# A change to a kernel

A Trainium2 kernel in Tile for eight cores. Each change is traced through the code before it is run; then its result is given, and at the end why.

## The inputs

From the reference program:

~~~python
kernel_name = 'mk_vit_tower_d1_tok_img768_r4_48a25b'
~~~

The reference program's inputs, by name, type and shape, before any split over the cores:

~~~text
x: bfloat16 [64, 3, 96, 96]
L0_tok_conv_w: bfloat16 [192, 3, 16, 16]
L0_tok_conv_b: bfloat16 [192]
L0_tok_pos_table: bfloat16 [1024, 192]
L0_attn_Wq: bfloat16 [192, 192]
L0_attn_Wk: bfloat16 [192, 192]
L0_attn_bk: bfloat16 [192]
L0_attn_Wv: bfloat16 [192, 192]
L0_attn_bv: bfloat16 [192]
L0_attn_gq: bfloat16 [192]
L0_attn_gk: bfloat16 [192]
L0_attn_Wo: bfloat16 [192, 192]
L0_attn_bo: bfloat16 [192]
L0_ffn_Ws: bfloat16 [192, 9]
L0_ffn_bs: bfloat16 [9]
L0_ffn_W1: bfloat16 [9, 192, 768]
L0_ffn_b1: bfloat16 [9, 768]
L0_ffn_W2: bfloat16 [9, 768, 192]
L0_ffn_b2: bfloat16 [9, 192]
~~~

## The kernel

This version passes the check below.

~~~python
import numpy as np
import concourse.bass as bass
import concourse.tile as tile
from concourse import mybir
from concourse.masks import make_identity
from concourse.libnrt import PhysicalAddress, get_dma_mask_from_physical, logical_to_physical_core_id
BF = mybir.dt.bfloat16
F32 = mybir.dt.float32
F16 = mybir.dt.float16
I16 = mybir.dt.int16
I32 = mybir.dt.int32
ACT = mybir.ActivationFunctionType
ALU = mybir.AluOpType
AX = mybir.AxisListType
NE = 9
C = 32
NO = 8
ND = 3
NB = 8 + NO
NS = NB * C
def input_shard_spec():
    return {"x": (("core_a", "core_b", "hbm"), None, None, None)}
def _pos_rows():
    b = np.arange(1.0 / 32, 1.0, 1.0 / 32, dtype=np.float32)
    f = np.arange(0.0, 1.0 - 1e-06, 1.0 / 6, dtype=np.float32)
    r = np.searchsorted(b, f, side="right")
    return [int(v) for v in r]
def kernel(tc, ins, outs):
    nc = tc.nc
    out = outs[0][:]
    ins = {k: v[:] for k, v in ins.items()}
    V, S, G, T = nc.vector, nc.scalar, nc.gpsimd, nc.tensor
    x = ins["x"]
    pr = _pos_rows()
    with (
        tc.sbuf_pool(name="const", bufs=1) as cp,
        tc.sbuf_pool(name="work", bufs=1) as wp,
        tc.psum_pool(name="ps", bufs=5) as pp,
    ):
        with tc.manual_schedule(engines={mybir.EngineType.PE, mybir.EngineType.Activation, mybir.EngineType.DVE, mybir.EngineType.Pool}):
            ident = cp.tile([128, 128], BF, name="ident")
            make_identity(nc, ident[:])
            ones = cp.tile([96, 128], BF, name="ones")
            V.memset(ones[:], 1.0)
            eps = cp.tile([128, 1], F32, name="eps")
            V.memset(eps[:], 1e-5)
            zer = cp.tile([128, 256], BF, name="zer")
            V.memset(zer[:], 0.0)
            made = [0]
            def at(i, n=1):
                made[0] += 1
                return pp.tile([128, 512 * n], F32, name="bk", tag="k%d" % made[0], bufs=1, offset=2048 * i)
            hb = [at(0), at(1)]
            wb = at(4)
            def bank(dt=F32, i=None):
                if i is None:
                    turn[0] = (turn[0] + 1) % 5
                    i = [2, 3, 5, 6, 7][turn[0]]
                b = at(i)[:]
                return b if dt == F32 else b.bitcast(dt)
            turn = [0]
            def warm(n, first=False):
                for i in range(n):
                    T.matmul(wb[:, 0:256], zer[:, 0:128], zer[:], start=(first and i == 0), stop=False, skip_group_check=True)
            T.matmul(hb[1][:, 256:512], zer[:, 0:128], zer[:], start=True, stop=False, skip_group_check=True)
            T.matmul(hb[0][:, 256:512], zer[:, 0:128], zer[:], start=True, stop=False, skip_group_check=True)
            def warm_h(n):
                for i in range(n):
                    T.matmul(hb[0][0:96, 384:512], zer[:, 0:96], zer[:, 0:128], start=False, stop=False,
                             skip_group_check=True)
            X = wp.tile([96, 3, 8, 96], BF, name="X")
            def load_x(c, q):
                q.dma_start(out=X[:, c].rearrange("g p w -> g (p w)"),
                            in_=x[:, c].rearrange("b (g p) w -> g b (p w)", p=8))
            cw = wp.tile([96, 2, 768], BF, name="cw")
            load_x(0, nc.sync)
            load_x(1, nc.scalar)
            cws = ins["L0_tok_conv_w"].rearrange("(a p) c h w -> p a (c h w)", a=2)
            nc.sync.dma_start(out=cw[:, :, 0:384], in_=cws[:, :, 0:384])
            load_x(2, nc.sync)
            nc.sync.dma_start(out=cw[:, :, 384:768], in_=cws[:, :, 384:768])
            S.preload_act_table_set("natural_log_exp_and_others")
            wnat = wp.tile([96, 4, 2, 194], BF, name="wnat")
            V.memset(wnat[:, 0, :, 192:193], 0.0)
            gq = cp.tile([96, 2], BF, name="gq")
            gk = cp.tile([96, 2], BF, name="gk")
            def load_w(wi, q):
                q.dma_start(out=wnat[:, wi, :, 0:192],
                            in_=ins["L0_attn_W" + "qkvo"[wi]].rearrange("(a p) d -> p a d", a=2))
            def load_b(wi, q):
                q.dma_start(out=wnat[:, wi, :, 192], in_=ins["L0_attn_b" + "qkvo"[wi]].rearrange("(a p) -> p a", a=2))
            posb = cp.tile([96, 192], BF, name="posb")
            V.memset(posb[:], 0.0)
            pt = ins["L0_tok_pos_table"]
            with nc.allow_non_contiguous_dma(reason="small"):
                load_w(0, nc.sync)
                load_w(1, nc.sync)
                load_b(1, nc.sync)
                load_w(2, nc.sync)
                load_w(3, nc.sync)
                load_b(2, nc.sync)
                load_b(3, nc.sync)
                nc.sync.dma_start(out=gq[:], in_=ins["L0_attn_gq"].rearrange("(a p) -> p a", a=2))
                nc.sync.dma_start(out=gk[:], in_=ins["L0_attn_gk"].rearrange("(a p) -> p a", a=2))
            s1, s2 = pr[1] - pr[0], pr[3] - pr[0]
            assert pr == [pr[0] + s1 * (i % 3) + s2 * (i // 3) for i in range(6)]
            for i in range(6):
                src = bass.AP(tensor=pt.tensor, offset=pt.offset + (pr[i] * 32 + pr[0]) * 192,
                              ap=[[s2 * 192, 2], [s1 * 192, 3], [1, 192]])
                G.dma_start(out=posb[6 * i : 6 * i + 6, :], in_=src)
            G.dma_start(out=posb[36:37, :], in_=ins["L0_tok_conv_b"].unsqueeze(0))
            w1t = [cp.tile([105, NE, 2, 768], BF, name="w1"), cp.tile([105, NO, 2, 768], BF, name="w1o")]
            w2t = [cp.tile([128, NE, 3, 2, 192], BF, name="w2"), cp.tile([128, NO, 3, 2, 192], BF, name="w2o")]
            b2c = cp.tile([96, 192], BF, name="b2c")
            for e0, e1 in ((0, 1), (1, 3), (3, 6), (6, 9)):
                if e0 == 1:
                    for g, ne in ((0, NE), (1, NO)):
                        nc.sync.dma_start(out=w1t[g][96:105, :, 0, :],
                                          in_=ins["L0_ffn_b1"].unsqueeze(1).to_broadcast([NE, ne, 768]))
                    nc.sync.dma_start(out=b2c[:], in_=ins["L0_ffn_b2"][0:1].to_broadcast([96, 192]))
                nc.sync.dma_start(
                    out=w1t[0][0:96, e0:e1].rearrange("p e a f -> p (e a) f"),
                    in_=ins["L0_ffn_W1"][e0:e1].rearrange("e (a p) f -> p (e a) f", a=2))
                nc.sync.dma_start(
                    out=w2t[0][:, e0:e1].rearrange("p e j r d -> p (e j) (r d)"),
                    in_=ins["L0_ffn_W2"][e0:e1].rearrange("e (j p r) d -> p (e j) (r d)", j=3, r=2))
            ws = cp.tile([97, 2, NE], BF, name="ws")
            with nc.allow_non_contiguous_dma(reason="small"):
                G.dma_start(out=ws[0:96], in_=ins["L0_ffn_Ws"].rearrange("(a p) e -> p a e", a=2))
            G.dma_start(out=ws[96:97, 0, :], in_=ins["L0_ffn_bs"].unsqueeze(0))
            b2s = cp.tile([128, 2, 192], BF, name="b2s")
            for i in range(4):
                nc.sync.dma_start(out=b2s[32 * i : 32 * i + 32],
                                  in_=ins["L0_ffn_b2"][1 + i : 9 : 4].unsqueeze(0).to_broadcast([32, 2, 192]))
            b2o = cp.tile([128, 2, 192], BF, name="b2o")
            oneh = cp.tile([96, 8, 36], BF, name="oneh")
            V.memset(oneh[:], 1.0)
            V.tensor_copy(oneh[0:36], ident[0:36, 0:36].unsqueeze(1).to_broadcast([36, 8, 36]))
            identf = cp.tile([96, 96], F16, name="identf")
            V.tensor_copy(identf[:], ident[0:96, 0:96])
            cen = cp.tile([96, 2, 192], BF, name="cen")
            V.memset(cen[:], -1.0)
            for o in range(2):
                V.tensor_scalar(cen[:, o, 96 * o : 96 * o + 96], ident[0:96, 0:96], 192.0, -1.0,
                                op0=ALU.mult, op1=ALU.add)
            xT = wp.tile([97, 2, 320], BF, name="xT")
            keo = wp.tile([96, 2, 2, 320], BF, name="keo")
            sqk = wp.tile([96, 2, 320], BF, name="sqk")
            oT = wp.tile([97, 2, 288], BF, name="oT")
            x2T = wp.tile([97, 3, 2, 96], BF, name="x2T")
            ve = wp.tile([128, 4, 2, 12, 16], BF, name="ve")
            bm = cp.tile([96, 6], F32, name="bm")
            G.memset(bm[:], 1.0)
            G.affine_select(out=bm[:], in_=bm[:], pattern=[[-16, 6]], compare_op=ALU.is_ge,
                            fill=0.0, base=0, channel_multiplier=1)
            G.affine_select(out=bm[:], in_=bm[:], pattern=[[16, 6]], compare_op=ALU.is_ge,
                            fill=0.0, base=15, channel_multiplier=-1)
            pm = cp.tile([96, 2], F32, name="pm")
            G.tensor_tensor(pm[:], bm[:, 0:2], bm[:, 2:4], ALU.add)
            G.tensor_tensor(pm[:], pm[:], bm[:, 4:6], ALU.add)
            V.memset(xT[:, :, 288:320], 0.0)
            pmb = pm[:].unsqueeze(2).to_broadcast([96, 2, 288])
            V.memset(keo[:, :, :, 288:320], 0.0)
            V.memset(sqk[:, :, 288:320], 0.0)
            G.memset(ve[:], 0.0)
            G.memset(xT[96:97, 1, 0:288], 1.0)
            G.memset(oT[96:97, 1, :], 1.0)
            G.memset(x2T[96:97, :, 0, :], 1.0)
            gg = cp.tile([96, 2], F32, name="gg")
            G.tensor_tensor(gg[:], gq[:], gk[:], ALU.mult)
            G.tensor_scalar(gg[:], gg[:], 0.25, None, op0=ALU.mult)
            U = cp.tile([96, 96], BF, name="U")
            G.memset(U[:], 1.0)
            G.affine_select(out=U[:], in_=U[:], pattern=[[1, 96]], compare_op=ALU.is_gt, fill=0.0,
                            base=0, channel_multiplier=-1)
            desc = cp.tile([96, NE], F32, name="desc")
            G.iota(desc[:], pattern=[[-1, NE]], base=16, channel_multiplier=0, allow_small_or_imprecise_dtypes=True)
            Arow = cp.tile([96, 7, 9], BF, name="Arow")
            G.memset(Arow[:], 0.0)
            G.iota(Arow[0:1, 4:7], pattern=[[0, 3], [C, NE]], base=-C, channel_multiplier=0,
                   allow_small_or_imprecise_dtypes=True)
            G.memset(Arow[0:1, 4:7, 0:1], 16384.0)
            cD = cp.tile([96, NE], F32, name="cD")
            G.iota(cD[:], pattern=[[-C, NE]], base=8 * C, channel_multiplier=0, allow_small_or_imprecise_dtypes=True)
            G.memset(cD[:, 0:1], 0.0)
            thr = cp.tile([96, NO], F32, name="thr")
            G.iota(thr[:], pattern=[[C, NO]], base=C, channel_multiplier=0, allow_small_or_imprecise_dtypes=True)
            on8 = cp.tile([96, 64], F32, name="on8")
            G.memset(on8[:], 1.0)
            bix = cp.tile([1, NO], F32, name="bix")
            G.iota(bix[:], pattern=[[1, NO]], base=0, channel_multiplier=0, allow_small_or_imprecise_dtypes=True)
            ios = cp.tile([96, NS], I16, name="ios")
            G.iota(ios[:], pattern=[[1, NS]], base=0, channel_multiplier=0)
            ioc = cp.tile([128, 4], F32, name="ioc")
            G.iota(ioc[:], pattern=[[128, 4]], base=0, channel_multiplier=1, allow_small_or_imprecise_dtypes=True)
            inc = wp.tile([96, 88], F32, name="inc")
            G.memset(inc[:], 0.0)
            xk = wp.tile([128, 6, 8, 6, 6], BF, name="xk")
            Xr = wp.tile([96, 3, 6, 8, 16], BF, name="Xr")
            cwT = [cp.tile([128, 3, 192], BF, name="cwT", tag="cwT%d" % i) for i in range(2)]
            pxs = []
            def reorder(c):
                V.tensor_copy(Xr[:, c], X[:, c].rearrange("g p (j q) -> g j p q", q=16))
            def tr(c):
                px = bank(BF)
                pxs.append(px)
                for j in range(6):
                    T.transpose(px[:, j * 96 : j * 96 + 96], Xr[:, c, j].rearrange("g p q -> g (p q)"),
                                ident[0:96, 0:96])
            def cpk(c):
                for ph in range(2):
                    dst = xk[:, 2 * c + ph].rearrange("p b i j -> p j i b")
                    srct = pxs[c][:, 0:576].rearrange("p (j i h b) -> p h j i b", j=6, i=6, h=2)[:, ph]
                    if c == 0:
                        V.tensor_copy(dst, srct)
                    else:
                        S.copy(dst, srct)
            def trc(k2):
                pc = bank(BF)
                for kk in range(3):
                    for a in range(2):
                        k = 3 * k2 + kk
                        T.transpose(pc[:, kk * 192 + a * 96 : kk * 192 + a * 96 + 96],
                                    cw[:, a, k * 128 : k * 128 + 128], ident[0:96, 0:96])
                pcs.append(pc)
            def cpw(k2):
                V.tensor_copy(cwT[k2][:], pcs[k2][:, 0:576].rearrange("p (k h) -> p k h", k=3))
            pcs = []
            warm(9, True)
            reorder(0)
            tr(0)
            reorder(1)
            warm(1)
            tr(1)
            cpk(0)
            cpk(1)
            trc(0)
            reorder(2)
            tr(2)
            cpw(0)
            cpk(2)
            trc(1)
            cpw(1)
            xkf = xk[:].rearrange("p k b i j -> p k (b i j)")
            oneh_f = oneh[:].rearrange("p b t -> p (b t)")
            H = [hb[1][0:96, 0:192], hb[0][0:96, 0:192], hb[0][0:96, 192:384]]
            for k in range(3):
                for t in range(3):
                    T.matmul(H[t], xkf[:, k, t::3], cwT[k // 3][:, k % 3, :], start=(k == 0 and t != 2), stop=False,
                             skip_group_check=True)
            for t in range(3):
                for k in range(3, 6):
                    T.matmul(H[t], xkf[:, k, t::3], cwT[k // 3][:, k % 3, :], start=False, stop=False, skip_group_check=True)
                T.matmul(H[t], oneh_f[:, t::3], posb[:], start=False, stop=False, skip_group_check=True)
            wT = [cp.tile([97, 2, 192], BF, name="wT", tag="wT%d" % i) for i in range(4)]
            pws = []
            for w in range(2):
                p = bank(F32, (2, 5)[w])
                pws.append(p)
                for a in range(2):
                    for o in range(2):
                        T.matmul(p[0:97, a * 192 : a * 192 + 192],
                                 wnat[:, w, o, a * 96 : a * 96 + 97], cen[:, o, :],
                                 start=(a == 0 and o == 0), stop=(o == 1), skip_group_check=True)
            pvo = bank(BF, 3)
            for wi in range(2, 4):
                for a in range(2):
                    for o in range(2):
                        c0 = (wi - 2) * 384 + a * 192 + o * 96
                        T.transpose(pvo[0:97, c0 : c0 + 96],
                                    wnat[:, wi, o, a * 96 : a * 96 + 97], ident[0:96, 0:96])
            warm(6)
            def evac(w):
                S.activation(wT[w][:], pws[w][0:97, 0:384].rearrange("p (a d) -> p a d", a=2), ACT.Copy,
                             scale=1.0 / 192)
            def stats(tag):
                mv = wp.tile([96, 3, 2], F32, name="mv" + tag)
                r = wp.tile([96, 3], F32, name="r" + tag)
                st = [wp.tile([96, 6], F32, name="st" + tag, tag="st%s%d" % (tag, t)) for t in range(3)]
                def rstd(t0, t1):
                    S.activation(r[:, t0:t1], mv[:, t0:t1, 1], ACT.Ln, bias=eps[0:96])
                    S.activation(r[:, t0:t1], r[:, t0:t1], ACT.Exp, scale=-0.5)
                V.bn_stats(st[0][:], H[0])
                V.bn_aggr(mv[:, 0, :], st[0][:])
                rstd(0, 1)
                V.bn_stats(st[1][:], H[1])
                V.bn_stats(st[2][:], H[2])
                for t in range(1, 3):
                    V.bn_aggr(mv[:, t, :], st[t][:])
                    rstd(t, t + 1)
                return mv, r
            mv1, r1 = stats("1")
            xl = wp.tile([96, 3, 192], BF, name="xl")
            evac(0)
            def normalise(t, dst, mv, r, n):
                src = H[t] if n == 0 else H[t].rearrange("p (a d) -> p a d", a=2)
                V.tensor_scalar(dst, src, mv[:, t, 0:1], r[:, t : t + 1], op0=ALU.subtract, op1=ALU.mult)
            for t in range(3):
                normalise(t, xl[:, t, :], mv1, r1, 0)
                px = bank(BF, (6, 7, 6)[t])
                for a in range(2):
                    T.transpose(px[0:96, 96 * a : 96 * a + 96], xl[:, t, a * 96 : a * 96 + 96], ident[0:96, 0:96])
                S.copy(xT[0:96, :, t:288:3], px[0:96, 0:192].rearrange("p (a c) -> p a c", a=2))
                if t == 0:
                    warm(2)
            for t in range(3):
                T.matmul(H[t], ident[0:96, 0:96], xl[:, t, :], start=False, stop=False, skip_group_check=True)
            V.tensor_scalar(wT[1][:], pws[1][0:97, 0:384].rearrange("p (a d) -> p a d", a=2), 1.0 / 192, None,
                            op0=ALU.mult)
            for wi in range(2, 4):
                V.tensor_copy(wT[wi][:],
                              pvo[0:97, (wi - 2) * 384 : (wi - 1) * 384].rearrange("p (a d) -> p a d", a=2))
            sq = wp.tile([96, 2, 288], BF, name="sq")
            rs = [wp.tile([96, 144], F32, name="rs", tag="rs%d" % g) for g in range(2)]
            qn = [wp.tile([96, 2, 144], BF, name="qn", tag="qn%d" % g) for g in range(2)]
            vsb = wp.tile([128, 4, 192], F32, name="vsb")
            rk = wp.tile([128, 4], F32, name="rk")
            bq = [at(7), at(6)]
            b5 = at(5)
            pq = [b[0:96, 0:288] for b in bq]
            pk = [b5[0:96, 0:288], hb[1][0:96, 192:480]]
            pss = at(2)[0:96, 0:288]
            pv01 = at(3)[:, 0:384]
            pv = [pv01[:, 0:192], pv01[:, 192:384], bq[0][:, 288:480], bq[1][:, 288:480]]
            psk = hb[1][:, 480:484]
            def proj(w, a, p, start=True):
                T.matmul(p, wT[w][0:96, 0, a * 96 : a * 96 + 96], xT[0:96, 0, 0:288], start=start, stop=False,
                         skip_group_check=not start)
                T.matmul(p, wT[w][0 : 96 + w, 1, a * 96 : a * 96 + 96], xT[0 : 96 + w, 1, 0:288], start=False, stop=True,
                         skip_group_check=not start)
            def vproj(g):
                for u in range(2):
                    for i in range(2):
                        for a in range(2):
                            c0 = (4 * g + 2 * u + i) * 36
                            kk = 96 + a
                            T.matmul(pv[2 * g + u][64 * i : 64 * i + 64], xT[0:kk, a, c0 : c0 + 64],
                                     wT[2][0:kk, a, :], start=(a == 0), stop=(a == 1))
            def vcopy(g):
                if g == 0:
                    S.copy(vsb[:, 0:2, :], pv01.rearrange("p (b d) -> p b d", b=2))
                else:
                    S.copy(vsb[:, 2, :], pv[2])
                    S.copy(vsb[:, 3, :], pv[3])
            def rms():
                for g in range(2):
                    S.activation(rs[g][:], pss[:, 144 * g : 144 * g + 144], ACT.Ln, bias=eps[0:96], scale=1.0 / 192)
                for g in range(2):
                    S.activation(rs[g][:], rs[g][:], ACT.Exp, scale=-0.5)
            def qnorm(g):
                gs = slice(144 * g, 144 * g + 144)
                for a in range(2):
                    V.scalar_tensor_tensor(out=qn[g][:, a, :], in0=pq[a][:, gs], scalar=gg[:, a : a + 1], in1=rs[g][:],
                                           op0=ALU.mult, op1=ALU.mult)
            for a in range(2):
                proj(0, a, pq[a])
                S.activation(sq[:, a, :], pq[a], ACT.Square)
            proj(1, 0, pk[0])
            for a in range(2):
                T.matmul(pss, ones[0:96, 0:96], sq[:, a, :], start=(a == 0), stop=(a == 1))
            proj(1, 1, pk[1], False)
            vproj(0)
            vproj(1)
            warm_h(6)
            for a in range(2):
                V.tensor_tensor(keo[:, a, :, 0:288], pk[a].unsqueeze(1).to_broadcast([96, 2, 288]), pmb, ALU.mult)
            rms()
            qnorm(0)
            qnorm(1)
            vcopy(0)
            for a in range(2):
                S.activation(sqk[:, a, 0:288], pk[a], ACT.Square)
            def key_rms():
                for p2 in range(4):
                    for i in range(2):
                        for a in range(2):
                            c0 = (2 * p2 + i) * 36
                            T.matmul(psk[64 * i : 64 * i + 64, p2 : p2 + 1], sqk[:, a, c0 : c0 + 64], ones[0:96, 0:1],
                                     start=False, stop=(a == 1), skip_group_check=True)
                vcopy(1)
                S.activation(rk[:], psk, ACT.Ln, bias=eps[:], scale=1.0 / 192)
                S.activation(rk[:], rk[:], ACT.Exp, scale=-0.5)
            E = wp.tile([128, 4, 2, 3, 2, 36], BF, name="E")
            z = wp.tile([128, 4, 12], F32, name="z")
            gb = {}
            def score(g):
                gb[g] = at(2 + 3 * g, 3)[:].rearrange("p (j c) -> p j c", j=3)
                for u in range(2):
                    for a in range(2):
                        for o in range(2):
                            for i in range(2):
                                for jj in range(3):
                                    c0 = (2 * u + i) * 36
                                    d0 = 144 * u + 72 * a + 36 * o
                                    T.matmul(gb[g][64 * i : 64 * i + 64, jj, d0 : d0 + 36],
                                             keo[32 * jj : 32 * jj + 32, a, o, 144 * g + c0 : 144 * g + c0 + 64],
                                             qn[g][32 * jj : 32 * jj + 32, a, c0 : c0 + 36],
                                             start=(u == 0 and a == 0 and o == 0), stop=False, skip_group_check=True)
            def maxes(g):
                nm = wp.tile([128, 3, 8], BF, name="nm", tag="nm%d" % g)
                V.tensor_reduce(nm[:], gb[g][:, :, 0:288].rearrange("p j (h q) -> p j h q", h=8), axis=AX.X, op=ALU.max,
                                negate=True)
                for jj in range(3):
                    T.matmul(gb[g][:, jj, 0:288], ident[:], nm[:, jj, :].unsqueeze(2).to_broadcast([128, 8, 36]),
                             start=False, stop=True, skip_group_check=True)
            def expo(p2):
                g, u = p2 // 2, p2 % 2
                S.activation(E[:, p2].rearrange("p a j o q -> p j a (o q)"),
                             gb[g][:, :, 144 * u : 144 * u + 144].rearrange("p j (a c) -> p j a c", a=2), ACT.Exp,
                             scale=rk[:, p2 : p2 + 1])
            def zsum(p2):
                V.tensor_reduce(z[:, p2], E[:, p2].rearrange("p a j o q -> p (a j o) q"), axis=AX.X, op=ALU.add)
            def values(p2, e):
                vv = ve[:, p2].rearrange("p o h d -> p (o h d)")
                dst = bass.AP(tensor=vv.tensor, offset=vv.offset,
                              ap=[list(vv.ap[0]), [32, 6], [208, 2], [1, 16]])
                e.tensor_tensor(
                    dst, vsb[:, p2, :].rearrange("p (h two d) -> p h two d", two=2, d=16),
                    z[:, p2].rearrange("p (h o) -> p h o", o=2).unsqueeze(3).to_broadcast([128, 6, 2, 16]),
                    ALU.mult)
            def mix(p2):
                for a in range(2):
                    for o in range(2):
                        for jj in range(3):
                            for i in range(2):
                                hp_ = 3 * a + jj
                                T.matmul(po[p2 // 2][i][32 * jj : 32 * jj + 32, a * 144 + p2 * 36 : a * 144 + p2 * 36 + 36],
                                         ve[64 * i : 64 * i + 36, p2, o, 2 * hp_ : 2 * hp_ + 2, :],
                                         E[64 * i : 64 * i + 36, p2, a, jj, o, :],
                                         start=(o == 0), stop=(o == 1))
            def o_copy(g):
                for i in range(2):
                    dst = oT[0:96].rearrange("p a (g two q) -> p a two g q", two=2, q=36)[:, :, i, 2 * g : 2 * g + 2]
                    src = po[g][i][0:96, 0:288].rearrange("p (a g q) -> p a g q", a=2, g=4)[:, :, 2 * g : 2 * g + 2]
                    (V.tensor_copy if g and i == 0 else S.copy)(dst, src)
            score(0)
            key_rms()
            warm_h(4)
            score(1)
            maxes(0)
            warm_h(6)
            maxes(1)
            warm_h(28)
            for p2 in range(4):
                expo(p2)
            zsum(0)
            zsum(1)
            V.reciprocal(z[:, 0:2], z[:, 0:2])
            values(0, G)
            values(1, G)
            zsum(2)
            S.activation(z[:, 2], z[:, 2], ACT.Ln)
            S.activation(z[:, 2], z[:, 2], ACT.Exp, scale=-1.0)
            values(2, G)
            zsum(3)
            V.reciprocal(z[:, 3], z[:, 3])
            values(3, V)
            po = [[at(2), at(3)], [at(5), at(6)]]
            mix(0)
            warm_h(4)
            mix(1)
            o_copy(0)
            warm_h(3)
            mix(2)
            mix(3)
            o_copy(1)
            land = wp.tile([96, 8, 3, 192], BF, name="land")
            hr = wp.tile([128, NB, 6, C], BF, name="hr")
            G.memset(land[:].rearrange("p r t d -> p (r t d)").bitcast(F32), 0.0)
            warm_h(7)
            for t in range(3):
                for a in range(2):
                    T.matmul(H[t], oT[0 : 96 + a, a, t::3], wT[3][0 : 96 + a, a, :], start=False, stop=(a == 1),
                             skip_group_check=True)
            wb = at(4)
            warm(9, True)
            mv2, r2 = stats("2")
            x2a = wp.tile([96, 3, 2, 105], BF, name="x2a")
            def x2_t(t):
                px = bank(BF)
                for a in range(2):
                    T.transpose(px[0:96, 96 * a : 96 * a + 96], x2a[:, t, a, 0:96], ident[0:96, 0:96])
                if t == 0:
                    warm(1)
                (S.copy if t < 1 else V.tensor_copy)(x2T[0:96, t],
                              px[0:96, 0:192].rearrange("p (a c) -> p a c", a=2))
            pl = [hb[1][0:96, 256 : 256 + NE], hb[1][0:96, 272 : 272 + NE], hb[0][0:96, 400 : 400 + NE]]
            pl01 = hb[1][0:96, 256:288].rearrange("p (t e) -> p t e", t=2)[:, :, 0:NE]
            def router(t):
                for a in range(2):
                    kk = 97 - a
                    T.matmul(pl[t], x2T[0:kk, t, a, :], ws[0:kk, a, :],
                             start=(a == 0), stop=(a == 1))
            m = wp.tile([96, 3], F32, name="m")
            wm = wp.tile([96, 3], F32, name="wm")
            w9 = wp.tile([96, 3, NE], F32, name="w9")
            zl = wp.tile([96, 3, NE], F32, name="zl")
            oh = x2a[:, :, 0, 96:105]
            hc = wp.tile([128, 6, 288], BF, name="hc")
            def fsl(f):
                j, r = f // 2, f % 2
                return slice(j * 256 + r, (j + 1) * 256, 2)
            c1 = {}
            def common1(f, lo=0, hi=3):
                if lo == 0:
                    c1[f] = bank()
                p = c1[f]
                for a in range(2):
                    kk = 97 - a
                    T.matmul(p[:, 96 * lo : 96 * hi], w1t[0][0:kk, 0, a, fsl(f)], x2T[0:kk, lo:hi, a, :],
                             start=(a == 0), stop=(a == 1))
                if hi < 3:
                    return
                S.activation(hc[:, f, :], p[:, 0:288], ACT.Gelu)
            normalise(0, x2a[:, 0, :, 0:96], mv2, r2, 1)
            normalise(1, x2a[:, 1, :, 0:96], mv2, r2, 1)
            x2_t(0)
            normalise(2, x2a[:, 2, :, 0:96], mv2, r2, 1)
            x2_t(1)
            router(0)
            common1(0, 0, 1)
            common1(1, 0, 1)
            x2_t(2)
            router(1)
            common1(2, 0, 1)
            common1(3, 0, 1)
            V.tensor_reduce(m[:, 0:2], pl01, axis=AX.X, op=ALU.max)
            common1(0, 1, 2)
            common1(1, 1, 2)
            router(2)
            V.tensor_tensor(zl[:, 0:2], pl01, m[:, 0:2].unsqueeze(2).to_broadcast([96, 2, NE]), ALU.subtract)
            V.tensor_reduce(m[:, 2:3], pl[2], axis=AX.X, op=ALU.max)
            V.scalar_tensor_tensor(out=w9[:, 0:2], in0=zl[:, 0:2], scalar=0.0,
                                   in1=desc[:].unsqueeze(1).to_broadcast([96, 2, NE]), op0=ALU.is_equal, op1=ALU.mult)
            V.scalar_tensor_tensor(out=w9[:, 2], in0=pl[2], scalar=m[:, 2:3], in1=desc[:], op0=ALU.is_equal, op1=ALU.mult)
            V.tensor_reduce(wm[:, 0:2], w9[:, 0:2], axis=AX.X, op=ALU.max)
            V.tensor_reduce(wm[:, 2:3], w9[:, 2], axis=AX.X, op=ALU.max)
            V.tensor_tensor(oh[:, 0:2], w9[:, 0:2], wm[:, 0:2].unsqueeze(2).to_broadcast([96, 2, NE]), ALU.is_equal)
            V.tensor_scalar(oh[:, 2], w9[:, 2], wm[:, 2:3], None, op0=ALU.is_equal)
            dum = wp.tile([96, 1], F32, name="dum")
            S.activation(dum[:], r2[:, 2:3], ACT.Gelu)
            pd = wb[:, 320:383]
            T.matmul(pd[0:96, 0:63], ones[0:96, 0:96], Arow[:].rearrange("p t e -> p (t e)"), start=True, stop=False,
                     skip_group_check=True)
            th = wp.tile([96, 2, 3, NE], F32, name="th")
            pz = wp.tile([96, 3], F32, name="pz")
            c0 = wp.tile([96, 3], F32, name="c0")
            common1(0, 2, 3)
            common1(1, 2, 3)
            common1(2, 1, 3)
            common1(3, 1, 3)
            common1(4)
            for t in range(3):
                T.matmul(pd[0:96, 9 * (t + 1) : 36], ones[0:96, 0:96],
                         x2a[:, t, 0:1, 96:105].to_broadcast([96, 3 - t, NE]), start=False, stop=False,
                         skip_group_check=True)
                if t < 2:
                    T.matmul(pd[0:96, 36 + 9 * (t + 1) : 63], ones[0:96, 0:96],
                             x2a[:, t, 0:1, 96:105].to_broadcast([96, 2 - t, NE]), start=False, stop=False,
                             skip_group_check=True)
            for q in (0, 36):
                T.matmul(pd[0:96, q : q + 27], U[:], oh, start=False, stop=True, skip_group_check=True)
            cnt = pd[0:96, 28:36]
            rank = pd[0:96, 0:27].rearrange("p (t e) -> p t e", t=3)
            R = pd[0:96, 36:63].rearrange("p (t e) -> p t e", t=3)
            common1(5)
            h1 = wp.tile([96, 3, 192], F32, name="h1")
            S.copy(h1[:, 1:3, :], hb[0][0:96, 0:384].rearrange("p (t d) -> p t d", t=2))
            S.copy(h1[:, 0, :], H[0])
            cmp0 = wp.tile([96, 8, NO], F32, name="cmp0")
            V.tensor_tensor(cmp0[:], cnt.unsqueeze(2).to_broadcast([96, 8, NO]),
                            thr[:].unsqueeze(1).to_broadcast([96, 8, NO]), ALU.is_gt)
            ge = wp.tile([96, 3, NE], F32, name="ge")
            og = wp.tile([96, 3, 3, NE], F32, name="og")
            V.scalar_tensor_tensor(out=ge[:], in0=rank, scalar=float(C), in1=oh, op0=ALU.is_ge, op1=ALU.mult)
            cmp = wp.tile([1, NO, 8], F32, name="cmp")
            eo = wp.tile([1, NO], F32, name="eo")
            eoi = wp.tile([1, NO], I32, name="eoi")
            V.tensor_tensor_scan(out=inc[:, 16:80], data0=on8[:], data1=cmp0[:].rearrange("p e k -> p (e k)"), initial=0.0,
                                 op0=ALU.mult, op1=ALU.add)
            V.tensor_tensor(og[:, :, 0, :], R, oh, ALU.mult)
            V.tensor_tensor(og[:, :, 2, :], ge[:], cD[:].unsqueeze(1).to_broadcast([96, 3, NE]), ALU.mult)
            V.tensor_tensor(cmp[:], inc[0:1, 23:80:8].unsqueeze(1).to_broadcast([1, NO, 8]),
                            bix[:].unsqueeze(2).to_broadcast([1, NO, 8]), ALU.is_le)
            V.scalar_tensor_tensor(out=og[:, :, 1, :], in0=inc[:, 7:72:8].unsqueeze(1).to_broadcast([96, 3, NE]),
                                   scalar=float(C), in1=ge[:], op0=ALU.mult, op1=ALU.mult)
            V.tensor_reduce(eo[:], cmp[:], axis=AX.X, op=ALU.add)
            pos = wp.tile([96, 3], F32, name="pos")
            V.tensor_reduce(pos[:], og[:].rearrange("p t x e -> p t (x e)"), axis=AX.X, op=ALU.add)
            V.tensor_scalar(eoi[:], eo[:], 1.0, 8.0, op0=ALU.add, op1=ALU.min)
            Pn = [wp.tile([96, NS], BF, name="Pn", tag="Pn%d" % t) for t in range(3)]
            V.tensor_scalar(Pn[0][:], ios[:], pos[:, 0:1], None, op0=ALU.is_equal)
            V.tensor_scalar(Pn[1][:], ios[:], pos[:, 1:2], None, op0=ALU.is_equal)
            V.tensor_scalar(Pn[2][:], ios[:], pos[:, 2:3], None, op0=ALU.is_equal)
            pos16 = wp.tile([96, 3], F16, name="pos16")
            V.tensor_copy(pos16[:], pos[:])
            V.tensor_scalar(zl[:, 2], pl[2], m[:, 2:3], None, op0=ALU.subtract)
            clamped = "eoi is clamped to 0 .. 8 when it is made"
            ed, dd = mybir.EngineType.DVE, NO - ND
            _, ev = nc.values_load_multi_w_load_instructions(
                eoi[0:1, 0:NO], engines=(mybir.EngineType.SP,), min_val=0, max_val=8,
                skip_runtime_bounds_check_because=clamped)
            for b in range(ND):
                nc.sync.dma_start(
                    out=w1t[1][0:96, dd + b],
                    in_=ins["L0_ffn_W1"][bass.ds(ev[dd + b], 1)].rearrange("e (a p) f -> p (e a) f", a=2))
            for b in range(ND):
                nc.sync.dma_start(
                    out=w2t[1][:, dd + b].rearrange("p j r d -> p j (r d)"),
                    in_=ins["L0_ffn_W2"][bass.ds(ev[dd + b], 1)].rearrange("e (j p r) d -> p (e j) (r d)", j=3, r=2))
            for b in range(NO):
                nc.sync.dma_start(out=b2o[32 * (b % 4) : 32 * (b % 4) + 32, b // 4],
                                  in_=ins["L0_ffn_b2"][bass.ds(ev[b], 1)].to_broadcast([32, 192]))
            _, evs = nc.values_load_multi_w_load_instructions(
                eoi[0:1, 0:dd], engines=(ed,), min_val=0, max_val=8, skip_runtime_bounds_check_because=clamped)
            acc = wp.tile([96, 3, 192], F32, name="acc")
            pcs2 = {}
            def common2(*ts):
                for t in ts:
                    pcs2[t] = bank()
                for f in range(6):
                    for t in ts:
                        T.matmul(pcs2[t][0:96, 0:192], hc[:, f, 96 * t : 96 * t + 96], w2t[0][:, 0, f // 2, f % 2, :],
                                 start=(f == 0), stop=(f == 5))
                for t in ts:
                    S.copy(acc[:, t, :], pcs2[t][0:96, 0:192])
                    G.tensor_tensor(acc[:, t, :], acc[:, t, :], b2c[:], ALU.add)
            def acc2(t):
                G.tensor_tensor(acc[:, t, :], acc[:, t, :], c0[:, t : t + 1].to_broadcast([96, 192]), ALU.mult)
                G.tensor_tensor(acc[:, t, :], acc[:, t, :], h1[:, t, :], ALU.add)
            common2(0, 1)
            common2(2)
            S.activation(th[:, 0], zl[:], ACT.Tanh, scale=0.5)
            xs = wp.tile([105, 2, NS], BF, name="xs")
            pg = [bank() for _ in range(4)]
            for t in range(3):
                for hs in range(2):
                    for a in range(2):
                        mm = 105 if a == 0 else 96
                        T.matmul(pg[2 * hs + a][0:mm, 0 : NS // 2], x2a[:, t, a, 0:mm],
                                 Pn[t][:, NS // 2 * hs : NS // 2 * hs + NS // 2],
                                 start=(t == 0), stop=(t == 2))
            pq = bank()
            for t in range(3):
                T.matmul(pq[:, 96 * t : 96 * t + 96], pos16[:, t : t + 1].to_broadcast([96, 128]), identf[:],
                         start=True, stop=True)
            def w1_copy(b):
                V.tensor_copy(w1t[1][0:96, b].unsqueeze(1), w1t[0][0:96, bass.ds(evs[b], 1)])
            def w2_copy(b):
                V.tensor_copy(w2t[1][:, b].rearrange("p j r d -> p (j r d)").unsqueeze(1),
                              w2t[0][:, bass.ds(evs[b], 1)].rearrange("p e j r d -> p e (j r d)"))
            for b in range(2):
                w1_copy(b)
            for hs in range(2):
                for a in range(2):
                    mm = 105 if a == 0 else 96
                    (V.tensor_copy if a + hs == 0 else S.copy)(
                        xs[0:mm, a, NS // 2 * hs : NS // 2 * hs + NS // 2], pg[2 * hs + a][0:mm, 0 : NS // 2])
            posr = wp.tile([128, 288], I16, name="posr")
            V.tensor_copy(posr[:], pq[:, 0:288])
            for b in range(2, dd):
                w1_copy(b)
            V.tensor_scalar(th[:, 1], th[:, 0], -1.0, 1.0, op0=ALU.mult, op1=ALU.add)
            V.reciprocal(th[:, 1], th[:, 1])
            V.scalar_tensor_tensor(out=th[:, 0], in0=th[:, 0], scalar=1.0, in1=th[:, 1], op0=ALU.add, op1=ALU.mult)
            V.tensor_reduce(pz[:], th[:, 0], axis=AX.X, op=ALU.add)
            V.reciprocal(pz[:], pz[:])
            V.scalar_tensor_tensor(out=c0[:], in0=x2a[:, :, 0, 96], scalar=-1.0, in1=pz[:], op0=ALU.add, op1=ALU.mult)
            V.tensor_scalar(c0[:], c0[:], 1.0, None, op0=ALU.add)
            for b in range(dd):
                w2_copy(b)
            PT = wp.tile([128, 4, 288], BF, name="PT")
            for c in range(4):
                V.tensor_scalar(PT[:, c, :], posr[:], ioc[:, c : c + 1], None, op0=ALU.is_equal)
            def wsel(blk):
                return (0, blk + 1) if blk < 8 else (1, blk - 8)
            y = wp.tile([128, 4, 192], BF, name="y")
            def layer1(k):
                p = bank()
                for i in range(2):
                    blk = 2 * k + i
                    g, e = wsel(blk)
                    for f in range(6):
                        for a in range(2):
                            kk = 105 if a == 0 else 96
                            T.matmul(p[:, 192 * i + C * f : 192 * i + C * f + C], w1t[g][0:kk, e, a, fsl(f)],
                                     xs[0:kk, a, C * blk : C * blk + C], start=(a == 0), stop=(a == 1))
                S.activation(hr[:, 2 * k : 2 * k + 2].rearrange("p b f s -> p (b f s)"), p[:, 0:384], ACT.Gelu)
            def layer2(c):
                p = bank()
                for f in range(6):
                    for i in range(4):
                        g, e = wsel(4 * c + i)
                        T.matmul(p[32 * i : 32 * i + 32, 0:192], hr[:, 4 * c + i, f, :], w2t[g][:, e, f // 2, f % 2, :],
                                 start=(f == 0), stop=(f == 5), skip_group_check=True)
                V.tensor_tensor(y[:, c, :], p[:, 0:192], b2s[:, c, :] if c < 2 else b2o[:, c - 2, :], ALU.add)
            for k in range(8):
                layer1(k)
            for c in range(4):
                layer2(c)
            for t in range(3):
                acc2(t)
            fin = [wp.tile([96, 192], BF, name="fin", tag="fin%d" % t) for t in range(3)]
            pf = [bank() for _ in range(3)]
            for ts, cs in (((0, 1), (0, 1, 2)), ((0, 1), (3,)), ((2,), (0, 1, 2, 3))):
                for t in ts:
                    for c in cs:
                        T.matmul(pf[t][0:96, 0:192], PT[:, c, 96 * t : 96 * t + 96], y[:, c, :],
                                 start=(c == 0), stop=(c == 3))
            for t in range(3):
                V.scalar_tensor_tensor(
                    out=fin[t][:], in0=pf[t][0:96, 0:192], scalar=pz[:, t : t + 1],
                    in1=acc[:, t, :], op0=ALU.mult, op1=ALU.add)
        with tc.collective(replica_groups=[list(range(8))], shared_outs=[land[:]], sems=3) as cc:
            for arm in tc.SwitchCoreId([mybir.EngineType.Pool], n=128):
                rank = arm.logical % 8
                phys = [logical_to_physical_core_id(arm.logical - rank + r) for r in range(8)]
                root = PhysicalAddress.from_phys(phys[0])
                masks = [get_dma_mask_from_physical(q, phys[0]) for q in phys]
                for t in range(3):
                    cc.remote_dma(land[:, rank, t], fin[t][:], remote_sem=cc.sems[t],
                                  pid=root.pnc, routing_id=root.rid, dma_engine_mask=masks[rank])
                if rank == 0:
                    for t in range(3):
                        cc.wait_inc(cc.sems[t], sum(bin(q).count("1") for q in masks), acquire=[land[:]])
        of = out.rearrange("(r g) s d -> r (g s) d", r=8).rearrange("r (p t) d -> p r (t d)", t=3)
        nc.sync.dma_start(out=of, in_=land[:].rearrange("p r t d -> p r (t d)"))
~~~

## The check

Each version is built for the chip and then run in the instruction-level simulator with its race detector on. The run must end, and the outputs must be finite and agree with the reference within bounds. A version can fail by a data race, a semaphore race, a deadlock, NaN or inf, wrong values, a read of memory that it has not written, or a refusal by the build. The simulator fills memory that was never written with NaN and refuses most reads of bytes that still belong to an earlier tile. Tile gives a tile its slot at its first write; tiles of one tag take their slots in the order in which the code first writes them, while other ready work may be reordered; a deadlock over slots is found when the kernel is built.

## Change 1, to the kernel above

~~~diff
--- before.py
+++ after.py
@@ -476,8 +476,10 @@
             warm(9, True)
             mv2, r2 = stats("2")
             x2a = wp.tile([96, 3, 2, 105], BF, name="x2a")
+            xb = []
             def x2_t(t):
                 px = bank(BF)
+                xb.append([2, 3, 5, 6, 7][turn[0]])
                 for a in range(2):
                     T.transpose(px[0:96, 96 * a : 96 * a + 96], x2a[:, t, a, 0:96], ident[0:96, 0:96])
                 if t == 0:
@@ -503,7 +505,7 @@
             c1 = {}
             def common1(f, lo=0, hi=3):
                 if lo == 0:
-                    c1[f] = bank()
+                    c1[f] = bank(F32, xb[2]) if f == 4 else bank()
                 p = c1[f]
                 for a in range(2):
                     kk = 97 - a
@@ -521,8 +523,8 @@
             common1(0, 0, 1)
             common1(1, 0, 1)
             x2_t(2)
+            common1(2, 0, 1)
             router(1)
-            common1(2, 0, 1)
             common1(3, 0, 1)
             V.tensor_reduce(m[:, 0:2], pl01, axis=AX.X, op=ALU.max)
             common1(0, 1, 2)
@@ -615,21 +617,22 @@
                 eoi[0:1, 0:dd], engines=(ed,), min_val=0, max_val=8, skip_runtime_bounds_check_because=clamped)
             acc = wp.tile([96, 3, 192], F32, name="acc")
             pcs2 = {}
-            def common2(*ts):
+            def common2(*ts, lo=0, hi=6):
                 for t in ts:
-                    pcs2[t] = bank()
-                for f in range(6):
+                    if lo == 0:
+                        pcs2[t] = bank()
+                for f in range(lo, hi):
                     for t in ts:
                         T.matmul(pcs2[t][0:96, 0:192], hc[:, f, 96 * t : 96 * t + 96], w2t[0][:, 0, f // 2, f % 2, :],
                                  start=(f == 0), stop=(f == 5))
-                for t in ts:
+                for t in ts if hi == 6 else ():
                     S.copy(acc[:, t, :], pcs2[t][0:96, 0:192])
                     G.tensor_tensor(acc[:, t, :], acc[:, t, :], b2c[:], ALU.add)
             def acc2(t):
                 G.tensor_tensor(acc[:, t, :], acc[:, t, :], c0[:, t : t + 1].to_broadcast([96, 192]), ALU.mult)
                 G.tensor_tensor(acc[:, t, :], acc[:, t, :], h1[:, t, :], ALU.add)
             common2(0, 1)
-            common2(2)
+            common2(2, hi=4)
             S.activation(th[:, 0], zl[:], ACT.Tanh, scale=0.5)
             xs = wp.tile([105, 2, NS], BF, name="xs")
             pg = [bank() for _ in range(4)]
@@ -640,7 +643,8 @@
                         T.matmul(pg[2 * hs + a][0:mm, 0 : NS // 2], x2a[:, t, a, 0:mm],
                                  Pn[t][:, NS // 2 * hs : NS // 2 * hs + NS // 2],
                                  start=(t == 0), stop=(t == 2))
-            pq = bank()
+            pq = bank(F32, 4)
+            turn[0] += 1
             for t in range(3):
                 T.matmul(pq[:, 96 * t : 96 * t + 96], pos16[:, t : t + 1].to_broadcast([96, 128]), identf[:],
                          start=True, stop=True)
@@ -656,6 +660,7 @@
                     mm = 105 if a == 0 else 96
                     (V.tensor_copy if a + hs == 0 else S.copy)(
                         xs[0:mm, a, NS // 2 * hs : NS // 2 * hs + NS // 2], pg[2 * hs + a][0:mm, 0 : NS // 2])
+            common2(2, lo=4)
             posr = wp.tile([128, 288], I16, name="posr")
             V.tensor_copy(posr[:], pq[:, 0:288])
             for b in range(2, dd):
~~~

### Trace

1. The diff, hunk by hunk.
 - Hunk 1: new list `xb`; `x2_t` appends the bank it just took.
 - Hunk 2: `common1(4)` takes bank `xb[2]` by number and no longer turns the rotation.
 - Hunk 3: `common1(2, 0, 1)` goes ahead of `router(1)` on TensorE.
 - Hunk 4: `common2` gains `lo`, `hi`; `common2(2, hi=4)` leaves its sum open, without `S.copy` or the Pool add.
 - Hunk 5: `pq` sits in bank 4, and `turn[0] += 1` follows.
 - Hunk 6: `common2(2, lo=4)` closes the sum after the `xs` copies.

2. The rotation before the change. `turn` starts at 0 and is advanced before use over [2, 3, 5, 6, 7]. The calls without a number are tr(0)→3, tr(1)→5, trc(0)→6, tr(2)→7, trc(1)→2, leaving `turn` = 0. The `bank(F32, (2, 5)[w])`, `bank(BF, 3)` and `(6, 7, 6)` calls do not turn it. Then x2_t(0)→3, x2_t(1)→5, common1(0)→6, common1(1)→7, x2_t(2)→2, common1(2)→3, common1(3)→5, with `turn` = 2. Hence `xb` = [3, 5, 2]. The append comes after `bank(BF)`, so it records the bank taken, and `xb[2]` exists before `common1(4)` runs.

3. The rotation after the change. common1(4) takes bank 2, common1(5)→6, common2(0, 1)→7 and 2, common2(2)→3, pg→5, 6, 7, 2 with `turn` = 0. `pq` takes 4; `turn[0] += 1` gives 1, still a legal index. layer1 k = 0..7 takes 5, 6, 7, 2, 3, 5, 6, 7; layer2 takes 2, 3, 5, 6; `pf` takes 7, 2, 3.

4. Could common1(4) overwrite live data in bank 2? The previous tile there is the `px` of x2_t(2). Its only reader is the copy `x2T[0:96, t]`, on VectorE for t = 2, written out before. `common1(0, 2, 3)` already needs that copy's result in `x2T` and stands earlier on TensorE. The new tile also waits for the old one's release. Bits left by the transposes are no matter, because a = 0 has `start=True`. Harmless.

5. common1(5) now goes to bank 6, last used by `c1[0]`. Its reader, the Gelu of `common1(0, 2, 3)`, precedes it in the code, as `hi < 3` is false there. No accessor of `c1[0]` comes later, so no cycle over the slot arises.

6. Hunk 3. `common1(2, 0, 1)` reads `x2T[0:kk, 0:1]`, written by x2_t(0), and `w1t[0]`. It writes columns 0:96 of bank 3, whose old tile is the `px` of x2_t(0), read by `S.copy` earlier. `router(1)` reads `x2T` t = 1, written by x2_t(1), and still precedes the VectorE `tensor_reduce` of `pl01`. Its `start=True` on bank 1 clears bits, but `pl[0]` is already complete and the Trainium skill's PSUM page says only bits are cleared, not data. The swap involves disjoint banks 1 and 3, so neither result changes.

7. Hunk 4's Python. `for t in ts if hi == 6 else ():` parses as a loop over a conditional expression. With `lo=4` no new bank is taken and `pcs2[2]` stays the tile in bank 3. The f values run 0..3, then 4..5; `start` is true only at f = 0, `stop` only at f = 5. All six products are counted once and in the old order.

8. Is bank 3 touched while the sum of t = 2 is open? Between f = 3 and f = 4 TensorE issues twelve `pg` matmuls into 5, 6, 7, 2 and three `pq` matmuls into 4. None has a `start=True` in bank 3. On trn2, `first_mm` clears only the bank it writes (the same PSUM page), so the bits in bank 3 hold, and f = 4, 5 add. Several open groups without `skip_group_check` already occur in `common2(0, 1)` and in `pg`, each in its own bank. The bank's former tile `c1[2]` was read by the Gelu of `common1(2, 1, 3)` before f = 0. The sum survives the gap.

9. pg slots. Bank 5 held `c1[3]`, bank 6 `c1[5]`, both consumed by Gelus; bank 7 held `pcs2[0]`, bank 2 `pcs2[1]`, both consumed by the copies of `common2(0, 1)`, which with `hi` = 6 are still issued. All four readers precede `pg`, with ScalarE in code order.

10. Does `pq` in bank 4 destroy `pd`? The second `wb = at(4)` holds `pd` in columns 320:383, with `cnt`, `rank` and `R` as views. `cnt` is read by `cmp0`, `rank` by `ge`, `R` by `og[:, :, 0, :]`; all three VectorE instructions stand before `Pn`. After `pq` no `warm` call and no other `wb` access remains. The new tile waits for those readers, and the TensorE stream ahead of `pq` needs `Pn`, which is later on VectorE than them. The fresh tag over an occupied offset is the same kind of takeover as `gb[0] = at(2, 3)` over bank 4. In the arm loop `rank` is rebound to an integer after all uses of the view.

11. `pq` itself: three `start=True` groups on disjoint 96-column strips, each complete in one matmul, so clearing bits loses nothing. The write covers columns 0:288 and `posr` reads exactly 0:288 on 128 partitions. The bytes read are all written.

12. Hunk 6 and cross-engine waiting. ScalarE now runs the copies of t = 0, 1, the Tanh, three `xs` copies, the copy of t = 2, then the layer1 Gelus. TensorE runs pg, pq, f = 4..5, layer1. The t = 2 copy needs f = 5, which needs only `hc` and `w2t[0]`, both ready long before. The `xs` copies need pg. No instruction waits on one behind it in either stream, so no cycle.

13. The Pool add on `acc[:, 2, :]` follows its ScalarE copy and precedes `acc2(2)`, which still comes after layer2. `S.copy` writes every byte of `acc[:, 2, :]` before the add reads it.

14. Later reuse. layer1(4) takes bank 3 after the t = 2 copy; layer1(0..3) take pg's banks after the `xs` copies; layer1(5..7) take 5, 6, 7 after earlier Gelus; layer2 takes 2, 3, 5, 6 after Gelus; pf takes 7 after the Gelu of layer1(7), 2 and 3 after the adds into `y`. Every previous reader precedes its successor.

15. Weighing. No fault was found. The riskiest new access is the split sum in bank 3 across pg and pq; the bank numbers 5, 6, 7, 2 and `bank(F32, 4)` close it. Next is `pq` over `pd`, closed by the last read `V.tensor_tensor(og[:, :, 0, :], R, oh, ALU.mult)`. The forecast is that the version passes.

Verdict before the run: it passes the check (chance of passing: 92 in 100).

### Result

The version passed the check.

## Why change 1 passed

A near version deadlocked:

~~~text
concourse.bass_interp.DeadlockException: Deadlock detected!
Tile bk_980 (needed by I-981, InstMatmult from kernel.py::648) is waiting for a slot of tag 'k43' of pool 'ps' (bufs=1); live tiles on the bytes of that tag's free slots: bk_957.
If tiles on the same bytes must be live at the same time, give one of them other bytes, for example with offset= or a larger ring window.
Core 0, ins I-982, InstMatmult from kernel.py::648 deadlocked waiting for instruction I-981, InstMatmult from kernel.py::648 to start in instruction I-982
Core 0, ins I-983, InstMatmult from kernel.py::648 deadlocked waiting for instruction I-981, InstMatmult from kernel.py::648 to start in instruction I-983
[cut]
~~~

From that version to this one:

~~~diff
--- before.py
+++ after.py
@@ -644,5 +644,6 @@
                                  Pn[t][:, NS // 2 * hs : NS // 2 * hs + NS // 2],
                                  start=(t == 0), stop=(t == 2))
-            pq = bank()
+            pq = bank(F32, 4)
+            turn[0] += 1
             for t in range(3):
                 T.matmul(pq[:, 96 * t : 96 * t + 96], pos16[:, t : t + 1].to_broadcast([96, 128]), identf[:],
~~~

The place most likely to break is the sum of `common2(2, hi=4)`, left open over `pg` and `pq`. Counting `bank()` over `[2, 3, 5, 6, 7]`, that sum sits in bank 3 and `pg` takes 5, 6, 7, 2. The next `bank()` would give 3 again.

The near version has `pq = bank()` and so asks for bank 3. Counting the `at` calls in code order, `pq` is the 43rd, which fits `'k43'`. The message's `bk_957` is then `pcs2[2]`, the only earlier tile in bank 3 with accessors still to come. Its slot is released only after its last accessors, the matmuls for f = 4, 5 and the `S.copy`, all written by `common2(2, lo=4)`. TensorE issues those behind the `pq` matmuls, so the first `pq` matmul waits for work that stands behind it.

`pq = bank(F32, 4)` breaks this cycle. Bank 4 holds the second `wb`, whose `pd` views are last read by `cmp0`, `ge` and `og[:, :, 0, :]`, all before `Pn`, which `pg` needs. `turn[0] += 1` keeps the rotation as `bank()` would have left it, so `layer1(0)` takes 5 and bank 3 returns only at `layer1(4)`, after the copy.

The deciding rule, from the message: a tile cannot get bytes on which another tile is live. The code supplies the order.

On a chip. No chip run of this version is shown, and a pass in the simulator leaves that open.

The trace in hindsight. The forecast was right. Steps 3, 8, 10 and 12 decided it: `pq` in bank 4, the open sum alone in bank 3, the last `pd` reads before `Pn`, and no instruction waiting on a later one. The rotation, the twelve `pg` matmuls and the three `xs` copies on ScalarE recount as stated. For the gap itself, step 8 tested bank 3 only for cleared bits; the near version shows that the sharper risk there was the slot wait, which steps 10 and 12 cover without saying that a plain `bank()` would have given 3. The pass settles, for the check, the takeover of bank 4 and the swap of `router(1)`.

To carry over. When `tc.manual_schedule` fixes TensorE's order, as here, and an accumulation in a rotating PSUM bank is split and its end moved behind other matmuls, count the rotation for every tile first written in the gap: one that lands on the open bank waits for matmuls behind it in the same TensorE order.
